# A change to a kernel

A Trainium2 kernel in raw Bass. Each change is traced through the code before it is run; then its result is given, and at the end why.

## The inputs

The reference program's inputs, by name, type and shape:

~~~text
L0_attn_inputs: float32 [16, 1024, 256]
L0_attn_ln1_scale: float32 [256]
L0_attn_ln1_bias: float32 [256]
L0_attn_wq: float32 [256, 16, 16]
L0_attn_wk: float32 [256, 16, 16]
L0_attn_wv: float32 [256, 16, 16]
L0_attn_wo: float32 [16, 16, 256]
L0_attn_ln2_scale: float32 [256]
L0_attn_ln2_bias: float32 [256]
L0_attn_w1: float32 [256, 1024]
L0_attn_b1: float32 [1024]
L0_attn_w2: float32 [1024, 256]
L0_attn_b2: float32 [256]
L0_ffn_weight: float32 [256, 256]
L0_ffn_bias: float32 [256]
L1_attn_Wq: float32 [256, 256]
L1_attn_Wk: float32 [256, 256]
L1_attn_Wv: float32 [256, 256]
L1_attn_Wb: float32 [256, 4]
L1_attn_conv_w_q: float32 [256, 4]
L1_attn_conv_w_k: float32 [256, 4]
L1_attn_conv_w_v: float32 [256, 4]
L1_attn_fir_short_w: float32 [4, 64, 5]
L1_attn_fir_long_w: float32 [4, 64, 64]
L1_attn_mlp_w1: float32 [272, 256]
L1_attn_mlp_b1: float32 [256]
L1_attn_mlp_w2: float32 [256, 4]
L1_attn_mlp_b2: float32 [4]
L1_attn_logit_temp: float32 [1]
L1_attn_conv_res_logit: float32 [4]
L1_attn_rms_w: float32 [64]
L1_attn_Wo: float32 [256, 256]
L1_ffn_scores: float32 [1024, 8]
L1_ffn_expert_weights: float32 [1024, 2]
L1_ffn_top_experts: int32 [1024, 2]
L1_ffn_w1: float32 [256, 2048]
L1_ffn_w2: float32 [2048, 256]
~~~

## The kernel

This version passes the check below. Parts that the changes do not touch are left out, as marked.

~~~python
from contextlib import ExitStack
import math
import concourse.bass as bass
import concourse.mybir as mybir
from concourse.alu_op_type import AluOpType as ALU
F32 = mybir.dt.float32
I32 = mybir.dt.int32
ACT = mybir.ActivationFunctionType
AX = mybir.AxisListType
P = 128
D = 256
C = D // P
SEQ = 1024
BANK = 512
BANKS = 8
# ... lines 16 to 21 left out
        for n, (stage, share) in enumerate(shares):
# ... lines 23 to 26 left out
def not_first(i, s, back):
    return s >= back or not isinstance(i, int) or i > 0
def run_pipelined(eng, order, iterations, stages, link=None, links=None, skip=None):
# ... lines 30 to 34 left out
        return sum(links_of(stage, s) for stage, s, late in order if late in parts)
# ... lines 36 to 38 left out
        for stage, s, late in order:
# ... lines 40 to 46 left out
    base = 0
# ... lines 48 to 59 left out
        self.base = base
        jobs = [(stage, s, late, job) for stage, s, late in order for job in jobs_of.get(stage, ())]
        self.turns = max(late for _, _, late in order)
        self.bank_of, self.rank, self.late, self.uses = {}, {}, {}, [0] * BANKS
        for n, (stage, s, late, job) in enumerate(jobs):
# ... lines 65 to 67 left out
    def bank(self, s, job):
        return self.bank_of[s, job]
    def free(self, i, s, job):
        b = self.bank_of[s, job]
        return (i + self.late[s, job]) * self.uses[b] + (self.base[b] + self.rank[s, job])
    def filled(self, i, s, job):
        return self.free(i, s, job) + 1
    def read(self, i, s, job):
        return self.free(i, s, job) + 1
    def after(self, iterations):
        return [base + (iterations + self.turns) * uses for base, uses in zip(self.base, self.uses)]
class Chain:
    def __init__(self, eng, sem):
        self.eng, self.sem, self.base, self.n = eng, sem, 0, 0
    def start(self, base):
        self.base, self.n = base, 0
    def mark(self, ins):
        ins.then_inc(self.sem, 1)
        self.n += 1
        return self.n
    def after(self, mark):
        self.eng.wait_ge(self.sem, self.base + mark)
# ... lines 90 to 93 left out
        self.full = [ctx.enter_context(nc.semaphore(f"bank_full{b}")) for b in range(BANKS)]
        self.read = [ctx.enter_context(nc.semaphore(f"bank_read{b}")) for b in range(BANKS)]
        self.count = [0] * BANKS
# ... lines 97 to 102 left out
    amax, scale, inv = q["amax"], q["scale"], q["inv"]
    rows = range(2)
# ... lines 105 to 141 left out
        ins = dve.tensor_tensor(blocks(dst[:, h]), tmp("r", h), scale[:, h, :, None].broadcast_to(wide), ALU.mult)
    return ins
QUANTISE_LINKS = 2 + 2 + 9 * 2
def constants(nc, ctx):
    def sb(name, shape):
        return ctx.enter_context(nc.sbuf_tensor(name, shape, F32))
    k = {
        "ident": sb("ident", [P, P]),
        "mirror": sb("mirror", [P, P]),
        "keep_causal": sb("keep_causal", [P, P]),
        "keep_below": sb("keep_below", [P, P]),
# ... lines 153 to 155 left out
    wrote = ctx.enter_context(nc.semaphore("constants_written"))
# ... lines 157 to 176 left out
def phase_a(nc, w, k, x, scratch, batches, banks):
    T = 2
    DEPTH = 3.5
    TOK = T * P
    STEPS = SEQ // TOK
    XS, OUTS = 4, 2
    H, DH = 16, 16
    HC = H // C
    STRIP = 2 * DH
    STRIPS = P // STRIP
    M = w["w1"].shape[1] // P
    FEATURE_EPS = 0.001
    TAPS = 4
    PER_BANK = BANK // TOK
    GELUS = M // PER_BANK
    shares = [("load", 8), ("ln1_stats", 2), ("ln1", 2), ("xnT", 2), ("qkv", 5), ("cum", 2), ("den", 3),
              ("phikT", 1), ("dS", 2), ("rdenT", 4), ("scores0", 5), ("scores1", 5), ("attn", 5), ("wo", 4),
              ("ln2_stats", 3), ("ln2", 3), ("x1nT", 3), ("mlp1", 9), ("mlp2", 8), ("lnA_stats", 3), ("lnA", 3),
              ("quant", 9), ("xdT", 2), ("ffn", 3), ("lnB_stats", 3), ("lnB", 3), ("xbT", 3), ("qkv1", 7),
              ("conv", 8), ("qkvT", 5)]
    order = pipelined(shares, STEPS, DEPTH)
    jobs_of = {
        "xnT": ["xnT"], "qkv": ["q", "k", "v"], "den": ["den"], "phikT": ["phikT"], "dS": ["dS"], "rdenT": ["rdenT"],
        "scores0": [f"scores0{r}" for r in range(STRIPS)], "scores1": [f"scores1{r}" for r in range(STRIPS)],
        "attn": ["attn"], "wo": ["wo"],
        "x1nT": ["x1nT"], "mlp1": [f"mlp1{j}" for j in range(GELUS)], "mlp2": ["mlp2"],
        "xdT": ["xdT"], "ffn": ["ffn"], "xbT": ["xbT"], "qkv1": ["raw0", "raw1", "raw2"],
        "qkvT": ["qkvT0", "qkvT1", "qkvT2"],
    }
    plan = PsumPlan(order, jobs_of, banks.count)
    x_v = x.rearrange("(n t p) d -> n p t d", t=T, p=P)
    out_v = {n: scratch[n].rearrange("(n t p) d -> n p t d", t=T, p=P) for n in ("xb", "q", "k", "v")}
    with ExitStack() as ctx:
        def sb(name, shape):
            return ctx.enter_context(nc.sbuf_tensor("a_" + name, shape, F32))
        def slots(name, shape, n):
            own = [sb(f"{name}{m}", shape) for m in range(n)]
            return [own[m % n] for m in range(STEPS)]
        def sem(name):
            return ctx.enter_context(nc.semaphore("a_" + name))
        def own_half(ap):
            return bass.AP(ap.tensor, ap.offset, [list(ap.ap[0]), [2 * STRIP, ap.shape[1] // 2], [STRIP + DH, 2], [1, DH]])
        psum = [ctx.enter_context(nc.psum_tensor(f"a_bank{b}", [P, BANK], F32)) for b in range(BANKS)]
        bank_full, bank_read = banks.full, banks.read
# ... lines 221 to 251 left out
        xb = slots("xb", [P, T, D], OUTS)
# ... lines 253 to 267 left out
        landed = sem("weights_landed")
# ... lines 269 to 277 left out
        made = sem("masks_made")
# ... lines 279 to 282 left out
            def _(sp):
                with nc.allow_non_contiguous_dma("weight columns, once"):
                    for dst, src in loads:
                        sp.dma_start(dst, src).then_inc(landed, 16)
                sp.wait_ge(landed, 16 * len(loads))
# ... lines 288 to 326 left out
            def _(pe):
                pe.wait_ge(w_turned, 1)
                for b in range(C):
                    for c in range(C):
                        ins = pe.transpose(psum[b][:, c * P:(c + 1) * P], ffn_dq[:, c, b * P:(b + 1) * P], k["ident"][:])
                ins.then_inc(w_turned, 1)
# ... lines 333 to 337 left out
        S = {n: sem(n) for n in names}
        x_in, xb_stored, qkv_stored = ([sem(f"{n}{m}") for m in range(count)] for n, count in (
            ("x_in", XS), ("xb_stored", OUTS), ("qkv_stored", OUTS)))
        def uses(i, s, n):
            return i * (STEPS // n) + s // n
        def seq(i, s):
            return i * STEPS + s + 1
        def back(i, s, n):
            return (i, s - n) if s >= n else (i - 1, s - n + STEPS)
        def alone(eng, sem_, value):
            eng.wait_ge(sem_, value)
            eng.sem_inc(S["waits_met"], 1)
        def in_sbuf(eng, i, s, job):
            eng.wait_ge(bank_read[plan.bank(s, job)], plan.read(i, s, job))
        def computed(eng, i, s, job):
            eng.wait_ge(bank_full[plan.bank(s, job)], plan.filled(i, s, job))
        def full(eng, i, s, job):
            computed(eng, i, s, job)
            return psum[plan.bank(s, job)]
        def freed(ins, s, job):
            ins.then_inc(bank_read[plan.bank(s, job)], 1)
# ... lines 359 to 362 left out
        block = ctx.enter_context(nc.Block())
        @block.sync
        def _(sp):
            def load(i, s):
                if not_first(i, s, STEPS):
                    alone(sp, bank_read[plan.bank(s, "mlp2")], plan.read(i - 1, s, "mlp2"))
                sp.dma_start(x_sb[s][:], x_v[i * STEPS + s]).then_inc(x_in[s % XS], 16)
# ... lines 370 to 422 left out
                def stage(i, s):
                    src = full(act, i, s, job)
                    for c in range(C):
                        ins = act.activation(dst[s][:, c], src[:, c * TOK:(c + 1) * TOK], ACT.Identity,
                                             scale=scale[:, c:c + 1], bias=bias[:, c:c + 1])
                    freed(ins, s, job)
                return stage
            def evacuate(job, dst):
                def stage(i, s):
                    src = full(act, i, s, job)
                    freed(act.activation(flat(dst[s][:]), src[:], ACT.Copy), s, job)
                return stage
# ... lines 435 to 454 left out
                        act.sem_inc(S["waits_met"], 1)
# ... lines 456 to 494 left out
        def _(dve):
# ... lines 496 to 546 left out
                                dve.sem_inc(S["waits_met"], 1)
# ... lines 548 to 554 left out
                def stage(i, s):
                    src = full(dve, i, s, job)
                    if other_ready is not None:
                        dve.wait_ge(other_ready, seq(i, s))
                    freed(dve.tensor_tensor(flat(dst[s][:]), src[:], flat(other[s][:]), ALU.add), s, job)
                    in_sbuf(dve, i, s, job)
# ... lines 561 to 567 left out
                    dve.sem_inc(S["waits_met"], 1)
# ... lines 569 to 602 left out
            links = {"quant": QUANTISE_LINKS, "conv": 3 * C * (TAPS - 2), "cum": C, "dS": [1] + [2] * (STEPS - 2) + [0],
# ... lines 604 to 607 left out
        def _(pe):
            ident = k["ident"]
            def open_bank(i, s, job, *read):
# ... lines 611 to 614 left out
                        pe.sem_inc(S["waits_met"], 1)
                pe.wait_ge(bank_read[banks_[-1]], plan.free(i, s, job))
                return psum[banks_[-1]]
            def fill(ins, s, job):
                ins.then_inc(bank_full[plan.bank(s, job)], 1)
# ... lines 620 to 753 left out
            def skip(i, s, stage):
                for job in jobs_of.get(stage, ()):
                    b = plan.bank(s, job)
                    open_bank(i, s, job)
                    pe.sem_inc(bank_full[b], 1)
                    pe.sem_inc(bank_read[b], 1)
            run_pipelined(pe, order, batches, stages, skip=skip)
    banks.count = plan.after(batches)
def phase_b(nc, w, k, scratch, batches, banks):
# ... lines 763 to 767 left out
    RING = 4
    TURNS = CH // QUAD // RING
    KINDS = [("long", w["fir_long"].shape[1], 64), ("short", w["fir_short"].shape[1], 32)]
    ROW = 2 * P
    plan = PsumPlan([("quad", u, 0) for u in range(RING)], {"quad": ["long", "short"]}, banks.count)
# ... lines 773 to 776 left out
    with ExitStack() as ctx:
        def sb(name, shape):
            return ctx.enter_context(nc.sbuf_tensor("b_" + name, shape, F32))
        def sem(name):
            return ctx.enter_context(nc.semaphore("b_" + name))
        psum = [ctx.enter_context(nc.psum_tensor(f"b_bank{b}", [P, BANK], F32)) for b in range(BANKS)]
# ... lines 783 to 787 left out
        rows = sb("rows", [P, len(KINDS), C, ROW])
        taps_in, rows_zeroed, rows_made, rows_out = sem("taps_in"), sem("rows_zeroed"), sem("rows_made"), sem("rows_out")
        with nc.Block() as block:
            @block.sync
            def _(sp):
# ... lines 793 to 798 left out
                sp.dma_start(padded[2 * D * ROW:2 * D * ROW + P].rearrange("(o k) -> o k", o=1),
                             rows[0:1, 0, 0, 0:P]).then_inc(rows_out, 16)
                sp.wait_ge(rows_out, 48)
            @block.vector
            def _(dve):
                dve.memset(rows[:], 0.0).then_inc(rows_zeroed, 1)
                dve.wait_ge(rows_zeroed, 1)
                dve.wait_ge(taps_in, 32)
                for kind, (n, taps_, _) in enumerate(KINDS):
                    ins = dve.tensor_copy(rows[:, kind, :, P - 1:P - 1 + taps_], taps[n][:, :, ::-1])
                ins.then_inc(rows_made, 1)
        v_in = sem("v_in")
        toeplitz_in = [sem(f"toeplitz_in{r}") for r in range(RING)]
        stored = {n: sem(f"stored_{n}") for n, _, _ in KINDS}
        waits_met = sem("waits_met")
        bank_full, bank_read, before = banks.full, banks.read, banks.count
        block = ctx.enter_context(nc.Block())
        def flips_of(b):
            return len(range(b, FLIPS, BANKS))
        def uses(b, i, g):
            return i + (min(g + 2, GROUPS) * flips_of(b) + before[b])
# ... lines 820 to 822 left out
        def _(sp):
            def load_v(g):
                if g:
                    b = (FLIPS - 1) % BANKS
                    sp.wait_ge(bank_full[b], flips_before(b, g - 1) + flips_of(b))
                sp.dma_start(v_raw[:], v_v[g]).then_inc(v_in, 16)
            load_v(0)
            for g in range(GROUPS):
                if g + 1 < GROUPS:
                    load_v(g + 1)
                with sp.Fori(g * TURNS, (g + 1) * TURNS) as i:
                    for u in range(RING):
                        b = plan.bank(u, "short")
                        sp.wait_ge(bank_full[b], uses(b, i, g))
                        sp.sem_inc(waits_met, 1)
# ... lines 838 to 844 left out
        def _(pe):
            def flip(g):
                pe.wait_ge(v_in, 16 * (g + 1))
                for n in range(FLIPS):
                    b = n % BANKS
                    pe.wait_ge(bank_read[b], flips_before(b, g) + n // BANKS)
                    ins = pe.matmul(psum[b][:], k["mirror"][:], v_raw[:].rearrange("p n c -> p (n c)")[:, n * BANK:(n + 1) * BANK],
                                    start=True, stop=True)
                    ins.then_inc(bank_full[b], 1)
            flip(0)
            for g in range(GROUPS):
                if g + 1 < GROUPS:
                    flip(g + 1)
                for b in range(min(FLIPS, BANKS)):
                    pe.wait_ge(bank_read[b], flips_before(b, g) + flips_of(b))
                with pe.Fori(g * TURNS, (g + 1) * TURNS) as i:
                    for u in range(RING):
                        pe.wait_ge(toeplitz_in[u], 32 * (i + 1))
                        for n, _, prev in KINDS:
                            b = plan.bank(u, n)
                            pe.wait_ge(bank_read[b], uses(b, i, g))
                            for j in range(QUAD):
                                channel = ((i - g * TURNS) * RING + u) * QUAD + j
                                src = v_sb[g % 2][:, :, bass.ds(channel, 1)]
                                dst = psum[b][:, j * NT:(j + 1) * NT]
# ... lines 870 to 875 left out
                            ins.then_inc(bank_full[b], 1)
        def take(eng, copy, name, g):
            for new in ([0, 1] if g == 0 else [g + 1] if g + 1 < GROUPS else []):
                for n in range(FLIPS):
                    b = n % BANKS
                    if b % 2 == [n for n, _, _ in KINDS].index(name):
                        eng.wait_ge(bank_full[b], flips_before(b, new) + n // BANKS + 1)
                        copy(v_sb[new % 2][:].rearrange("p n c -> p (n c)")[:, n * BANK:(n + 1) * BANK], psum[b][:])\
                            .then_inc(bank_read[b], 1)
            if g:
                eng.wait_ge(stored[name], 32 * g)
            with eng.Fori(g * TURNS, (g + 1) * TURNS) as i:
                for u in range(RING):
                    b = plan.bank(u, name)
                    eng.wait_ge(bank_full[b], uses(b, i, g) + 1)
                    channel = ((i - g * TURNS) * RING + u) * QUAD
                    copy(out_sb[name][:, :, bass.ds(channel, QUAD)],
                         psum[b][:, 0:QUAD * NT].rearrange("p (c n) -> p n c", c=QUAD)).then_inc(bank_read[b], 1)
        def store(eng, name, g):
            b = plan.bank(RING - 1, name)
            eng.wait_ge(bank_read[b], uses(b, (g + 1) * TURNS, g))
            for half in (slice(0, NT // 2), slice(NT // 2, NT)):
                eng.dma_start(out_v[name][g][:, half], out_sb[name][:, half]).then_inc(stored[name], 16)
        @block.scalar
        def _(act):
            for g in range(GROUPS):
                take(act, lambda dst, src: act.activation(dst, src, ACT.Copy), "long", g)
                store(act, "long", g)
            act.wait_ge(stored["long"], 32 * GROUPS)
        @block.vector
        def _(dve):
            for g in range(GROUPS):
                take(dve, dve.tensor_copy, "short", g)
        @block.gpsimd
        def _(pool):
            for g in range(GROUPS):
# ... lines 912 to 917 stand in the diff
    STEPS = LANES
    SLOTS = 8
    DEPTH = 7.4
    QKS, SRCS, OUTS = 4, 4, 4
    H, DH = 4, 64
    PAIRS = H // 2
    SRC = 4
    SHORT, LONG, DELTA, V = range(SRC)
    NSTAT = 4
    SIZES = [2 ** e for e in range(1, 7)]
    FLOOR = 0.08
    shares = [("load", 5), ("ssq", 2.24), ("norm", 2.05), ("turn_x", 0.19), ("turn_qk", 0.93), ("beta", 1.59),
              ("gram", 1.95), ("X1", 2.1), ("P2", 2.84), ("Q2", 2.25), ("X2", 2.28), ("P4", 0.71), ("Q4", 2.29),
              ("X4", 2.44), ("P8", 3.28), ("Q8", 0.43), ("X8", 3.42), ("P16", 2.15), ("Q16", 1.77), ("X16", 2.04),
# ... lines 932 to 935 left out
    order = pipelined(shares, STEPS, DEPTH)
    jobs_of = {"turn_x": ["xT"], "turn_qk": ["qkT"], "beta": ["beta"], "gram": ["KQ0", "KQ1", "AT"], "X1": ["XT1"],
               "u": ["u"], "o": ["o"], "dS": ["dS"], "statsT": ["statsT"], "pre": ["base", "pre0", "pre1"],
               "logits": ["logitsT", "logits"], "oT": ["oT"], "Wo": ["Wo"], "kS": ["kS"]}
    for size in SIZES:
        jobs_of |= {f"P{size}": [f"P{size}"], f"Q{size}": [f"Q{size}"], f"X{size}": [f"XT{size}"]}
    plan = PsumPlan(order, jobs_of, banks.count)
    def tiles(ap):
        return ap.rearrange("(l t p) d -> l t p d", l=LANES, p=P)
    in_v = {n: tiles(scratch[n]) for n in ("xb", "q", "k", "v", "short", "long")}
    y_v = tiles(out)
    xc_v = scratch["xc"].rearrange("(t p) d -> t p d", p=P)
    with ExitStack() as ctx:
        def sb(name, shape):
            return ctx.enter_context(nc.sbuf_tensor("c_" + name, shape, F32))
        def slots(name, shape, n=SLOTS):
            own = [sb(f"{name}{m}", shape) for m in range(n)]
            return [own[m % n] for m in range(SLOTS)]
        def sem(name):
            return ctx.enter_context(nc.semaphore("c_" + name))
        psum = [ctx.enter_context(nc.psum_tensor(f"c_bank{b}", [P, BANK], F32)) for b in range(BANKS)]
        Wo_sb = sb("Wo", [P, C, D])
        Wb_sb = sb("Wb", [P, C, P])
# ... lines 959 to 971 left out
        qk = slots("qk", [P, 2, D], QKS)
        x_b = slots("xb", [P, D])
        src = slots("src", [P, SRC, D], SRCS)
        squares = sb("squares", [P, 2, D])
# ... lines 976 to 978 left out
        qkT = slots("qkT", [P, 2, PAIRS, P], 4)
        own_T = slots("own_T", [P, PAIRS, 2, 2, P], 2)
        xT = slots("xT", [P, C, P])
        exp_b = slots("exp_b", [P, H])
        beta = slots("beta", [P, H])
        A = slots("A", [P, H, P], 2)
        AT = slots("AT", [P, H, P], 4)
        BT = slots("BT", [P, H, P], 4)
        X = slots("X", [P, H, P], 4)
# ... lines 988 to 997 left out
        base = slots("base", [P, C, P], 2)
# ... lines 999 to 1001 left out
        small = sb("small", [P, H])
        coef = slots("coef", [P, H, SRC])
# ... lines 1004 to 1011 left out
        on = [buffer[:].rearrange("p h d -> p (h d)") for buffer in z]
# ... lines 1013 to 1019 left out
        landed, zeroed, made, temp_ready, temp_exp = (sem(n) for n in (
            "weights_landed", "zeroed", "masks_made", "temp_ready", "temp_exp"))
        setup_chain = sem("setup_chain")
# ... lines 1023 to 1034 left out
        with nc.Block() as block:
# ... lines 1036 to 1045 left out
            def _(pool):
# ... lines 1047 to 1062 left out
                pool.affine_select(out=even, in_=even, compare_op=ALU.not_equal, fill=1.0, base=-1,
                                   pattern=[[-2, P // 2]], channel_multiplier=1)
                for n, size in enumerate(SIZES):
                    m = lower_half[:, n].rearrange("p (b k) -> p b k", k=size)
                    blocks = P // (2 * size)
                    pool.affine_select(out=m, in_=m, compare_op=ALU.is_ge, fill=0.0, base=-size,
                                       pattern=[[-2 * size, blocks], [0, size]], channel_multiplier=1).then_inc(made, 1)
                for n, size in enumerate(SIZES):
# ... lines 1071 to 1073 left out
                    ins = pool.affine_select(out=m, in_=m, compare_op=ALU.is_ge, fill=0.0, base=2 * size - 1,
                                             pattern=[[2 * size, blocks], [0, size]], channel_multiplier=-1)
# ... lines 1076 to 1078 left out
            def _(act):
                act.wait_ge(temp_ready, 1)
                act.activation(temp[:, 2:3], temp[:, 1:2], ACT.Exp, scale=-1.0).then_inc(temp_exp, 1)
                act.activation(res[:], res[:], ACT.Exp, scale=-1.0).then_inc(temp_exp, 1)
                act.wait_ge(temp_exp, 2)
                act.activation(temp[:, 3:4], temp[:, 2:3], ACT.Ln, bias=1.0).then_inc(temp_exp, 1)
# ... lines 1085 to 1105 left out
        bank_full, bank_read = banks.full, banks.read
        x_in, src_in, y_stored = ([sem(f"{n}{m}") for m in range(count)] for n, count in (
            ("x_in", QKS), ("src_in", SRCS), ("y_stored", OUTS)))
        xc_stored = sem("xc_stored")
        def seq(i, s):
            return i * STEPS + s + 1
        def uses(i, s, n):
            return i * (STEPS // n) + s // n
        def in_sbuf(eng, i, s, job):
            eng.wait_ge(bank_read[plan.bank(s, job)], plan.read(i, s, job))
        def full(eng, i, s, job):
            b = plan.bank(s, job)
            eng.wait_ge(bank_full[b], plan.filled(i, s, job))
            return psum[b]
# ... lines 1120 to 1125 left out
        def heads(ap, h=H):
            return ap.rearrange("p (h d) -> p h d", h=h)
        block = ctx.enter_context(nc.Block())
        @block.sync
        def _(sp):
            def alone(sem_, value):
                sp.wait_ge(sem_, value)
                sp.sem_inc(N["waits_met"], 1)
            def load(i, s):
                if not_first(i, s, SLOTS):
                    alone(N["y_ready"], seq(i, s) - SLOTS)
                if not_first(i, s, QKS):
                    alone(N["qkn_ready"], seq(i, s) - QKS)
                for dst, name in ((qk[s % SLOTS][:, 0], "q"), (qk[s % SLOTS][:, 1], "k"), (x_b[s % SLOTS][:], "xb")):
                    sp.dma_start(dst, in_v[name][s][i]).then_inc(x_in[s % QKS], 16)
# ... lines 1141 to 1156 left out
        def _(pool):
            def power(src_, dst, exponent, width, before, ready):
                def stage(i, s):
                    pool.wait_ge(before, seq(i, s))
                    pool.tensor_tensor(dst(s % SLOTS), src_(s % SLOTS), exponent[:, 0:width], ALU.pow).then_inc(ready, 1)
# ... lines 1162 to 1182 left out
            def exponent(i, s):
# ... lines 1184 to 1214 left out
        def _(act):
            def evacuate(i, s, job, dst, rows=P, **how):
                src_ = full(act, i, s, job)
                dst = dst.rearrange("p a b -> p (a b)")
                done_with(act.activation(dst, src_[0:rows, 0:dst.shape[1]], ACT.Copy, **how), s, job)
            def squares_of(i, s):
                act.wait_ge(x_in[s % QKS], 48 * (uses(i, s, QKS) + 1))
                if not_first(i, s, 1):
                    act.wait_ge(N["ssq_ready"], seq(i, s) - 1)
                act.activation(squares[:], qk[s % SLOTS][:], ACT.Square).then_inc(N["squares_ready"], 1)
            def second_blocks(i, s, size):
                src_ = full(act, i, s, f"XT{size}")
                def part(ap):
                    return ap.rearrange("p h (b two k) -> p h b two k", two=2, k=size)[:, :, :, 1]
                done_with(act.activation(part(XT[s % SLOTS][:]), part(heads(src_[:, 0:H * P])), ACT.Copy), s, f"XT{size}")
            def turn_qk(i, s):
                sl = s % SLOTS
                src_ = full(act, i, s, "qkT")
                for odd in range(2):
                    rows = slice(odd * DH, (odd + 1) * DH)
# ... lines 1235 to 1271 left out
                dve.tensor_scalar(ssq[s % SLOTS][:], ssq[s % SLOTS][:], 1e-12, None, ALU.add).then_inc(N["ssq_ready"], 1)
# ... lines 1273 to 1287 left out
                dve.tensor_tensor(X[sl][:], k["ident"][:, None, :].broadcast_to(wide), X[sl][:], ALU.subtract)\
                    .then_inc(N["X_ready"], 1)
            def keep_pairs(n, size):
                def stage(i, s):
                    src_ = full(dve, i, s, f"P{size}")
                    done_with(dve.tensor_tensor(
                        PX[s % SLOTS][:].rearrange("p h (b k) -> p h b k", k=size),
                        src_[:].rearrange("p (h b two k) -> p h b two k", h=H, two=2, k=size)[:, :, :, 0],
                        lower_half[:, n].rearrange("p (b k) -> p b k", k=size)[:, None].broadcast_to(
                            [P, H, P // 2 // size, size]), ALU.mult), s, f"P{size}")
# ... lines 1298 to 1372 left out
                dve.sem_inc(N["coef_ready"], 1)
# ... lines 1374 to 1394 left out
                    dve.sem_inc(N["waits_met"], 1)
# ... lines 1396 to 1425 left out
        def _(pe):
            ident = k["ident"]
            def open_bank(i, s, job):
                b = plan.bank(s, job)
                pe.wait_ge(bank_read[b], plan.free(i, s, job))
                return psum[b]
            def fill(ins, s, job):
                ins.then_inc(bank_full[plan.bank(s, job)], 1)
            def turn_x(i, s):
                dst = open_bank(i, s, "xT")
                pe.wait_ge(x_in[s % QKS], 48 * (uses(i, s, QKS) + 1))
                for c in range(C):
                    ins = pe.transpose(dst[:, c * P:(c + 1) * P], x_b[s % SLOTS][:, c * P:(c + 1) * P], ident[:])
                fill(ins, s, "xT")
# ... lines 1440 to 1463 left out
            def gram(i, s):
# ... lines 1465 to 1489 left out
                def stage(i, s):
                    in_sbuf(pe, i, s, f"P{size}")
                    pair = [PX[s % SLOTS][:, 2 * r:2 * r + 2].rearrange("p h k -> p (h k)") for r in range(PAIRS)]
                    per_head(i, s, f"Q{size}", lambda h: XT[s % SLOTS][:, h], lambda h: pair[h // 2], P)
                return stage
            def level_turn(size):
                def stage(i, s):
                    in_sbuf(pe, i, s, f"Q{size}")
                    turn_heads(i, s, f"XT{size}", X[s % SLOTS])
# ... lines 1499 to 1581 left out
            def skip(i, s, stage):
                for job in jobs_of.get(stage, ()):
                    b = plan.bank(s, job)
                    open_bank(i, s, job)
                    pe.sem_inc(bank_full[b], 1)
                    pe.sem_inc(bank_read[b], 1)
            run_pipelined(pe, order, TILES, stages, skip=skip)
    banks.count = plan.after(TILES)
def phase_d(nc, w, k, scratch, out, banks):
    TOK = w["expert_weights"].shape[0]
    T = TOK // P
    M = w["moe_w1"].shape[1] // P
    HALF = TOK // BANK
    PIECES = 4
    with ExitStack() as ctx:
        def sb(name, shape):
            return ctx.enter_context(nc.sbuf_tensor("d_" + name, shape, F32))
        def sem(name):
            return ctx.enter_context(nc.semaphore("d_" + name))
        psum = [ctx.enter_context(nc.psum_tensor(f"d_bank{b}", [P, BANK], F32)) for b in range(BANKS)]
# ... lines 1602 to 1606 left out
        xT = sb("xT", [P, C, TOK])
# ... lines 1608 to 1614 left out
        w1_in = [sem(f"w1_in{n}") for n in range(PIECES)]
        x_in, w2_in, stored, gain_ready, xs_ready, bn_ready, mv_ready, var_ready, rstd_ready, y_ready = (
            sem(n) for n in ("x_in", "w2_in", "stored", "gain_ready", "xs_ready", "bn_ready", "mv_ready",
                             "var_ready", "rstd_ready", "y_ready"))
        bank_full, bank_read = banks.full, banks.read
        jobs = [("xT", t) for t in range(T)] + [("hid", m, n) for m in range(M) for n in range(HALF)] + \
            [("y", t) for t in range(T)]
        bank = {job: j % BANKS for j, job in enumerate(jobs)}
        turn = {job: banks.count[j % BANKS] + j // BANKS for j, job in enumerate(jobs)}
        out_v = out[0:TOK].rearrange("(t p) d -> p t d", p=P)
        with nc.Block() as block:
            @block.sync
            def _(sp):
                sp.dma_start(x[:], scratch["xc"][0:TOK].rearrange("(t p) d -> p t d", p=P)).then_inc(x_in, 16)
                sp.dma_start(ew[:], w["expert_weights"].rearrange("(t p) k -> p t k", p=P)).then_inc(x_in, 16)
# ... lines 1630 to 1637 left out
            def _(pool):
                w2_v = w["moe_w2"].rearrange("(m p) n -> p m n", p=P)
                for n in range(PIECES):
                    rows = slice(n * M // PIECES, (n + 1) * M // PIECES)
                    pool.dma_start(w2[:, rows], w2_v[:, rows]).then_inc(w2_in, 16)
                pool.wait_ge(var_ready, 1)
                pool.tensor_tensor(rstd[:], var_eps[:], k["neg_half"][:, 0:T], ALU.pow).then_inc(rstd_ready, 1)
            def open_bank(pe, job):
                pe.wait_ge(bank_read[bank[job]], turn[job])
                return psum[bank[job]]
            def full(eng, job):
                eng.wait_ge(bank_full[bank[job]], turn[job] + 1)
                return psum[bank[job]]
            @block.tensor
            def _(pe):
                pe.wait_ge(x_in, 32)
                for t in range(T):
                    dst = open_bank(pe, ("xT", t))
                    for c in range(C):
                        ins = pe.transpose(dst[:, c * P:(c + 1) * P], x[:, t, c * P:(c + 1) * P], k["ident"][:])
                    ins.then_inc(bank_full[bank["xT", t]], 1)
                for m in range(M):
                    if m % (M // PIECES) == 0:
                        pe.wait_ge(w1_in[m // (M // PIECES)], 16)
                    for n in range(HALF):
                        dst = open_bank(pe, ("hid", m, n))
                        if m == 0:
                            for t in range(n * BANK // P, (n + 1) * BANK // P):
                                pe.wait_ge(bank_read[bank["xT", t]], turn["xT", t] + 1)
                        for c in range(C):
                            ins = pe.matmul(dst[:, :], w1[:, c, m * P:(m + 1) * P], xT[:, c, n * BANK:(n + 1) * BANK],
                                            start=(c == 0), stop=(c == C - 1))
                        ins.then_inc(bank_full[bank["hid", m, n]], 1)
                pe.wait_ge(w2_in, 16 * PIECES)
                for m in range(max(0, M - BANKS // HALF), M):
                    for n in range(HALF):
                        pe.wait_ge(bank_read[bank["hid", m, n]], turn["hid", m, n] + 1)
                for t in range(T):
                    dst = open_bank(pe, ("y", t))
# ... lines 1677 to 1679 left out
                    ins.then_inc(bank_full[bank["y", t]], 1)
            @block.scalar
            def _(act):
                for m in range(M):
                    for n in range(HALF):
                        job = ("hid", m, n)
                        act.activation(hid[:, m, n * BANK:(n + 1) * BANK], full(act, job)[:], ACT.Gelu_apprx_tanh)\
                            .then_inc(bank_read[bank[job]], 1)
            @block.vector
            def _(dve):
                dve.wait_ge(x_in, 32)
                dve.tensor_tensor(gain[:], ew[:, :, 0], ew[:, :, 1], ALU.add).then_inc(gain_ready, 1)
                for t in range(T):
                    dve.tensor_copy(xT[:, :, t * P:(t + 1) * P],
                                    full(dve, ("xT", t))[:, 0:C * P].rearrange("p (c n) -> p c n", c=C))\
                        .then_inc(bank_read[bank["xT", t]], 1)
                dve.wait_ge(gain_ready, 1)
                for t in range(T):
                    dve.scalar_tensor_tensor(xs[:, t], full(dve, ("y", t))[:, 0:D], gain[:, t:t + 1], x[:, t], ALU.mult,
# ... lines 1699 to 1702 left out
                    dve.wait_ge(bn_ready, t + 1)
                    dve.bn_aggr(mean_var[:, t], bn[:, t]).then_inc(mv_ready, 1)
                dve.wait_ge(mv_ready, T)
                dve.tensor_scalar(var_eps[:], mean_var[:, :, 1], 1e-5, None, ALU.add).then_inc(var_ready, 1)
                dve.wait_ge(rstd_ready, 1)
                for t in range(T):
                    ins = dve.tensor_scalar(y[:, t], xs[:, t], mean_var[:, t, 0:1], rstd[:, t:t + 1], ALU.subtract,
                                            ALU.mult)
                ins.then_inc(y_ready, 1)
def build(nc, w, out):
    x = w["x"].rearrange("b s d -> (b s) d")
    batches = w["x"].shape[0]
    tokens = batches * SEQ
# ... lines 1716 to 1721 stand in the diff
        k = constants(nc, ctx)
# ... lines 1723 to 1728 stand in the diff
    "x": "L0_attn_inputs", "ln1_scale": "L0_attn_ln1_scale", "ln1_bias": "L0_attn_ln1_bias",
    "wq": "L0_attn_wq", "wk": "L0_attn_wk", "wv": "L0_attn_wv", "wo": "L0_attn_wo",
    "ln2_scale": "L0_attn_ln2_scale", "ln2_bias": "L0_attn_ln2_bias",
    "w1": "L0_attn_w1", "b1": "L0_attn_b1", "w2": "L0_attn_w2", "b2": "L0_attn_b2",
    "ffn_weight": "L0_ffn_weight", "ffn_bias": "L0_ffn_bias",
    "Wq": "L1_attn_Wq", "Wk": "L1_attn_Wk", "Wv": "L1_attn_Wv", "Wb": "L1_attn_Wb",
    "conv_q": "L1_attn_conv_w_q", "conv_k": "L1_attn_conv_w_k", "conv_v": "L1_attn_conv_w_v",
    "fir_short": "L1_attn_fir_short_w", "fir_long": "L1_attn_fir_long_w",
    "gate_w1": "L1_attn_mlp_w1", "gate_b1": "L1_attn_mlp_b1", "gate_w2": "L1_attn_mlp_w2",
    "gate_b2": "L1_attn_mlp_b2", "logit_temp": "L1_attn_logit_temp", "conv_res": "L1_attn_conv_res_logit",
    "rms_w": "L1_attn_rms_w", "Wo": "L1_attn_Wo",
    "expert_weights": "L1_ffn_expert_weights", "moe_w1": "L1_ffn_w1", "moe_w2": "L1_ffn_w2",
}
_SHAPES = {"wq": (256, 256), "wk": (256, 256), "wv": (256, 256), "wo": (256, 256),
           "fir_short": (256, 5), "fir_long": (256, 64)}
def kernel(**inputs):
# ... lines 1745 to 1750 left out
    for name, source in _INS.items():
        a = _np.ascontiguousarray(inputs[source])
        a = a.reshape(_SHAPES.get(name, a.shape))
        arrays[f"in_{name}"] = a
        w[name] = nc.dram_tensor(f"in_{name}", a.shape, _mybir.dt.from_np(a.dtype), kind="ExternalInput").ap()
    shape = arrays["in_x"].shape
    out = nc.dram_tensor("out_0", shape, _mybir.dt.float32, kind="ExternalOutput").ap()
# ... lines 1758 to 1760 left out
~~~

## The check

Each version is built for the chip and then run in the instruction-level simulator with its race detector on. The run must end, and the outputs must be finite and agree with the reference within bounds. A version can fail by a data race, a semaphore race, a deadlock, NaN or inf, wrong values, a read of memory that it has not written, or a refusal by the build. The simulator fills memory that was never written with NaN and refuses most reads of bytes that still belong to an earlier tile.

## Change 1, to the kernel above

~~~diff
--- before.py
+++ after.py
@@ -912,6 +912,266 @@
                 store(pool, "short", g)
             pool.wait_ge(stored["short"], 32 * GROUPS)
     banks.count = [before[b] + GROUPS * (flips_of(b) + TURNS) for b in range(BANKS)]
+CUT = 32
+def more_scratch(nc, tokens):
+    shapes = {"coef": (tokens, 12), "below": (tokens // P, P // CUT * 4 * CUT * CUT),
+              "inverse": (tokens // P, P // CUT * 4 * CUT * CUT)}
+    return {n: nc.dram_tensor("scratch_" + n, shape, F32, kind="Internal").ap() for n, shape in shapes.items()}
+def phase_i(nc, w, k, scratch, batches, banks):
+    STEPS = 16
+    DEPTH = 28
+    ITERATIONS = batches * SEQ // P // STEPS
+    SLOTS = 4
+    H, DH = 4, 64
+    PAIRS = H // 2
+    BLOCKS = P // CUT
+    SETS = STEPS * H * BLOCKS // P
+    SIDE = CUT * CUT
+    shares = [("load", 2.0), ("squares", 1.0), ("xT", 0.3), ("beta", 0.5), ("powers", 1.0), ("scale", 1.0), ("kT", 0.5),
+              ("gram", 1.5), ("keep", 18.0), ("gather", 1.0), ("inverse", 1.2)]
+    order = pipelined(shares, STEPS, DEPTH)
+    jobs_of = {"xT": ["xT"], "beta": ["beta"], "kT": ["kT"], "gram": ["G0", "G1"]}
+    plan = PsumPlan(order, jobs_of, banks.count)
+    steps_of = [[0]] + [[2 * s - 1, 2 * s] for s in range(1, STEPS)]
+    def tiles(ap):
+        return ap.rearrange("(n p) d -> n p d", p=P)
+    in_v = {n: tiles(scratch[n]) for n in ("xb", "q", "k", "coef")}
+    below_v = scratch["below"].rearrange("n (h p j) -> n p h j", h=H, j=CUT)
+    sets_v = {n: scratch[n].rearrange("(i g n) (q m) -> i (n q) g m", g=SETS, n=STEPS // SETS, m=SIDE)
+              for n in ("below", "inverse")}
+    with ExitStack() as ctx:
+        def sb(name, shape):
+            return ctx.enter_context(nc.sbuf_tensor("i_" + name, shape, F32))
+        def slots(name, shape, n=SLOTS):
+            own = [sb(f"{name}{m}", shape) for m in range(n)]
+            return [own[m % n] for m in range(STEPS)]
+        def sem(name):
+            return ctx.enter_context(nc.semaphore("i_" + name))
+        psum = [ctx.enter_context(nc.psum_tensor(f"i_bank{b}", [P, BANK], F32)) for b in range(BANKS)]
+        bank_full, bank_read = banks.full, banks.read
+        Wb_sb = sb("Wb", [P, C, H])
+        exponent = sb("exponent", [P, 3, H])
+        keep_block = sb("keep_block", [P, CUT])
+        unit = sb("unit", [P, CUT, CUT])
+        qk = slots("qk", [P, 2, D])
+        x_b = slots("xb", [P, D])
+        xT = slots("xT", [P, C, P])
+        squares = slots("squares", [P, 2, D], 2)
+        base = slots("base", [P, 3, H])
+        coef = slots("coef", [P, 3, H])
+        kn = slots("kn", [P, D])
+        kT = slots("kT", [P, PAIRS, P])
+        below = slots("below", [P, H, CUT])
+        A = sb("A", [P, SETS, CUT, CUT])
+        T = sb("T", [P, SETS, CUT, CUT])
+        product = [sb(f"product{g}", [P, SIDE // 2]) for g in range(SETS)]
+        landed, made = sem("weights_landed"), sem("masks_made")
+        with nc.Block() as block:
+            @block.sync
+            def _(sp):
+                with nc.allow_non_contiguous_dma("small columns, once"):
+                    sp.dma_start(Wb_sb[:], w["Wb"].rearrange("(c p) n -> p c n", p=P)).then_inc(landed, 16)
+                sp.wait_ge(landed, 16)
+            @block.gpsimd
+            def _(pool):
+                pool.memset(exponent[:, 0:2], -0.5)
+                pool.memset(exponent[:, 2], 0.5)
+                pool.memset(unit[:], 0.0).then_inc(made, 1)
+                pool.wait_ge(made, 1)
+                pool.affine_select(out=unit[:], in_=unit[:], compare_op=ALU.not_equal, fill=1.0, base=0,
+                                   pattern=[[1, CUT], [-1, CUT]], channel_multiplier=0)
+            @block.vector
+            def _(dve):
+                for b in range(BLOCKS):
+                    rows = slice(b * CUT, (b + 1) * CUT)
+                    dve.tensor_copy(keep_block[rows], k["keep_below"][rows, rows])
+        names = ["squares_ready", "ssq_ready", "coef_ready", "kn_ready", "below_ready", "sets_in", "coef_stored",
+                 "inverse_ready", "inverse_stored", "dve_chain", "pool_chain", "waits_met"]
+        S = {n: sem(n) for n in names}
+        x_in, below_stored = ([sem(f"{n}{m}") for m in range(SLOTS)] for n in ("x_in", "below_stored"))
+        def seq(i, s):
+            return i * STEPS + s + 1
+        def uses(i, s, n):
+            return i * (STEPS // n) + s // n
+        def in_sbuf(eng, i, s, job):
+            eng.wait_ge(bank_read[plan.bank(s, job)], plan.read(i, s, job))
+        def full(eng, i, s, job):
+            eng.wait_ge(bank_full[plan.bank(s, job)], plan.filled(i, s, job))
+            return psum[plan.bank(s, job)]
+        def freed(ins, s, job):
+            ins.then_inc(bank_read[plan.bank(s, job)], 1)
+        def heads(ap, h=H):
+            return ap.rearrange("p (h d) -> p h d", h=h)
+        block = ctx.enter_context(nc.Block())
+        @block.sync
+        def _(sp):
+            def alone(sem_, value):
+                sp.wait_ge(sem_, value)
+                sp.sem_inc(S["waits_met"], 1)
+            def load(i, s):
+                if not_first(i, s, SLOTS):
+                    alone(S["kn_ready"], seq(i, s) - SLOTS)
+                    back = (i, s - SLOTS) if s >= SLOTS else (i - 1, s - SLOTS + STEPS)
+                    alone(bank_read[plan.bank(back[1], "xT")], plan.read(*back, "xT"))
+                for dst, name in ((qk[s][:, 0], "q"), (qk[s][:, 1], "k"), (x_b[s][:], "xb")):
+                    sp.dma_start(dst, in_v[name][i * STEPS + s]).then_inc(x_in[s % SLOTS], 16)
+            def store_coef(i, s):
+                alone(S["coef_ready"], seq(i, s))
+                sp.dma_start(in_v["coef"][i * STEPS + s], coef[s][:].rearrange("p n h -> p (n h)"))\
+                  .then_inc(S["coef_stored"], 16)
+            def store_below(i, s):
+                alone(S["below_ready"], seq(i, s))
+                sp.dma_start(below_v[i * STEPS + s], below[s][:]).then_inc(below_stored[s % SLOTS], 16)
+            def gather(i, s):
+                if s != 0:
+                    return
+                if not_first(i, s, STEPS):
+                    alone(S["inverse_ready"], i)
+                for m in range(SLOTS):
+                    alone(below_stored[m], 16 * (STEPS // SLOTS) * (i + 1))
+                sp.dma_start(A[:].rearrange("p g a b -> p g (a b)"), sets_v["below"][i]).then_inc(S["sets_in"], 16)
+            def store_inverse(i, s):
+                if s == STEPS - 1:
+                    alone(S["inverse_ready"], i + 1)
+                    sp.dma_start(sets_v["inverse"][i], T[:].rearrange("p g a b -> p g (a b)"))\
+                      .then_inc(S["inverse_stored"], 16)
+            run_pipelined(sp, order, ITERATIONS, {"load": load, "scale": store_coef, "keep": store_below,
+                                                  "gather": gather, "inverse": store_inverse})
+            sp.wait_ge(S["coef_stored"], 16 * ITERATIONS * STEPS)
+            sp.wait_ge(S["inverse_stored"], 16 * ITERATIONS)
+        @block.gpsimd
+        def _(pool):
+            def powers(i, s):
+                pool.wait_ge(S["ssq_ready"], seq(i, s))
+                in_sbuf(pool, i, s, "beta")
+                if not_first(i, s, SLOTS):
+                    pool.wait_ge(S["coef_stored"], 16 * (seq(i, s) - SLOTS))
+                link(pool.tensor_tensor(coef[s][:], base[s][:], exponent[:], ALU.pow))
+                link(pool.tensor_tensor(coef[s][:, 1], coef[s][:, 1], coef[s][:, 2], ALU.mult))
+                pool.sem_inc(S["coef_ready"], 1)
+            def scale(i, s):
+                pool.tensor_tensor(heads(kn[s][:]), heads(qk[s][:, 1]), coef[s][:, 1, :, None].broadcast_to([P, H, DH]),
+                                   ALU.mult).then_inc(S["kn_ready"], 1)
+            link = Chain(pool, S["pool_chain"])
+            run_pipelined(pool, order, ITERATIONS, {"powers": powers, "scale": scale}, link, {"powers": 2})
+        @block.scalar
+        def _(act):
+            def squares_of(i, s):
+                act.wait_ge(x_in[s % SLOTS], 48 * (uses(i, s, SLOTS) + 1))
+                if not_first(i, s, 2):
+                    act.wait_ge(S["ssq_ready"], seq(i, s) - 2)
+                act.activation(squares[s][:], qk[s][:], ACT.Square).then_inc(S["squares_ready"], 1)
+            def evacuate(job, dst):
+                def stage(i, s):
+                    src = full(act, i, s, job)
+                    freed(act.activation(dst[s][:].rearrange("p a b -> p (a b)"), src[:, 0:2 * P], ACT.Copy), s, job)
+                return stage
+            def beta(i, s):
+                if not_first(i, s, SLOTS):
+                    act.wait_ge(S["coef_ready"], seq(i, s) - SLOTS)
+                src = full(act, i, s, "beta")
+                freed(act.activation(base[s][:, 2], src[:, 0:H], ACT.Sigmoid), s, "beta")
+            run_pipelined(act, order, ITERATIONS, {"squares": squares_of, "xT": evacuate("xT", xT), "beta": beta,
+                                                   "kT": evacuate("kT", kT)})
+        @block.vector
+        def _(dve):
+            def sums(i, s):
+                dve.wait_ge(S["squares_ready"], seq(i, s))
+                if not_first(i, s, SLOTS):
+                    dve.wait_ge(S["coef_ready"], seq(i, s) - SLOTS)
+                both = base[s][:, 0:2].rearrange("p n h -> p (n h)")
+                link(dve.tensor_reduce(both, squares[s][:].rearrange("p n (h d) -> p (n h) d", h=H), AX.X, ALU.add))
+                dve.tensor_scalar(both, both, 1e-12, None, ALU.add).then_inc(S["ssq_ready"], 1)
+            def keep(i, s):
+                if not_first(i, s, SLOTS):
+                    dve.wait_ge(below_stored[s % SLOTS], 16 * uses(i, s, SLOTS))
+                for o in range(2):
+                    src = full(dve, i, s, f"G{o}")
+                    ins = dve.tensor_tensor(below[s][:].rearrange("p (r o) j -> p o r j", o=2)[:, o],
+                                            src[:, 0:PAIRS * CUT].rearrange("p (r j) -> p r j", r=PAIRS),
+                                            keep_block[:, None, :].broadcast_to([P, PAIRS, CUT]), ALU.mult)
+                    freed(ins, s, f"G{o}")
+                in_sbuf(dve, i, s, "G1")
+                dve.sem_inc(S["below_ready"], 1)
+            def invert(i, s):
+                if s == 0:
+                    dve.wait_ge(S["sets_in"], 16 * (i + 1))
+                    if not_first(i, s, STEPS):
+                        dve.wait_ge(S["inverse_stored"], 16 * i)
+                    for g in range(SETS):
+                        ins = dve.tensor_tensor(T[:, g].rearrange("p c r -> p r c"), unit[:], A[:, g], ALU.subtract)
+                    link(ins)
+                    return
+                for j in steps_of[s]:
+                    below_j = slice(j + 1, CUT)
+                    m = [0] * SETS
+                    for g in range(SETS):
+                        shape = [P, CUT - 1 - j, j]
+                        part = product[g][:, 0:shape[1] * j].rearrange("p (r c) -> p r c", c=j)
+                        m[g] = link.mark(dve.tensor_tensor(
+                            part, A[:, g, below_j, j:j + 1].broadcast_to(shape),
+                            T[:, g, 0:j, j:j + 1].rearrange("p c o -> p o c").broadcast_to(shape), ALU.mult))
+                    for g in range(SETS):
+                        rest = T[:, g, 0:j, below_j].rearrange("p c r -> p r c")
+                        part = product[g][:, 0:(CUT - 1 - j) * j].rearrange("p (r c) -> p r c", c=j)
+                        link.after(m[g])
+                        ins = dve.tensor_tensor(rest, rest, part, ALU.subtract)
+                        if g == SETS - 1 and j < CUT - 2:
+                            link(ins)
+                if s == STEPS - 1:
+                    ins.then_inc(S["inverse_ready"], 1)
+            links = {"squares": 1, "inverse": [1] + [2 * (SETS + 1)] * (STEPS - 2) + [2 * (SETS + 1) - 1]}
+            link = Chain(dve, S["dve_chain"])
+            run_pipelined(dve, order, ITERATIONS, {"squares": sums, "keep": keep, "inverse": invert}, link, links)
+        @block.tensor
+        def _(pe):
+            ident = k["ident"]
+            def open_bank(i, s, job, *read):
+                b = plan.bank(s, job)
+                for j in read:
+                    in_sbuf(pe, i, s, j)
+                    if plan.bank(s, j) == b:
+                        pe.sem_inc(S["waits_met"], 1)
+                pe.wait_ge(bank_read[b], plan.free(i, s, job))
+                return psum[b]
+            def fill(ins, s, job):
+                ins.then_inc(bank_full[plan.bank(s, job)], 1)
+            def turn_x(i, s):
+                dst = open_bank(i, s, "xT")
+                pe.wait_ge(x_in[s % SLOTS], 48 * (uses(i, s, SLOTS) + 1))
+                for c in range(C):
+                    ins = pe.transpose(dst[:, c * P:(c + 1) * P], x_b[s][:, c * P:(c + 1) * P], ident[:])
+                fill(ins, s, "xT")
+            def beta(i, s):
+                dst = open_bank(i, s, "beta", "xT")
+                for c in range(C):
+                    ins = pe.matmul(dst[:, 0:H], xT[s][:, c], Wb_sb[:, c], start=(c == 0), stop=(c == C - 1))
+                fill(ins, s, "beta")
+            def turn_k(i, s):
+                dst = open_bank(i, s, "kT")
+                pe.wait_ge(S["kn_ready"], seq(i, s))
+                for r in range(PAIRS):
+                    ins = pe.transpose(dst[:, r * P:(r + 1) * P], kn[s][:, r * P:(r + 1) * P], ident[:])
+                fill(ins, s, "kT")
+            def gram(i, s):
+                dst = [open_bank(i, s, "G0", "kT"), open_bank(i, s, "G1")]
+                pe.sem_inc(S["waits_met"], 1)
+                for r in range(PAIRS):
+                    for b in range(BLOCKS):
+                        block_ = slice(b * CUT, (b + 1) * CUT)
+                        for o in range(2):
+                            keys = kT[s][o * DH:(o + 1) * DH, r, block_]
+                            ins = pe.matmul(dst[o][block_, r * CUT:(r + 1) * CUT], keys, keys, start=True, stop=True)
+                            if r == PAIRS - 1 and b == BLOCKS - 1:
+                                fill(ins, s, f"G{o}")
+            def skip(i, s, stage):
+                for job in jobs_of.get(stage, ()):
+                    b = plan.bank(s, job)
+                    open_bank(i, s, job)
+                    pe.sem_inc(bank_full[b], 1)
+                    pe.sem_inc(bank_read[b], 1)
+            run_pipelined(pe, order, ITERATIONS, {"xT": turn_x, "beta": beta, "kT": turn_k, "gram": gram}, skip=skip)
+    banks.count = plan.after(ITERATIONS)
 def phase_c(nc, w, k, scratch, out, batches, banks):
     TILES = SEQ // P
     LANES = batches
@@ -1716,6 +1976,7 @@
     out = out.rearrange("b s d -> (b s) d")
     scratch = {n: nc.dram_tensor("scratch_" + n, (tokens, D), F32, kind="Internal").ap()
                for n in ("xb", "q", "k", "v", "short", "long")}
+    scratch |= more_scratch(nc, tokens)
     scratch["xc"] = nc.dram_tensor("scratch_xc", (SEQ, D), F32, kind="Internal").ap()
     scratch["filters"] = nc.dram_tensor("scratch_filters", (2 * D * 2 * P + P,), F32, kind="Internal").ap()
     with ExitStack() as ctx:
@@ -1723,6 +1984,7 @@
         banks = Banks(nc, ctx)
         phase_a(nc, w, k, x, scratch, batches, banks)
         phase_b(nc, w, k, scratch, batches, banks)
+        phase_i(nc, w, k, scratch, batches, banks)
         phase_c(nc, w, k, scratch, out, batches, banks)
         phase_d(nc, w, k, scratch, out, banks)
 _INS = {
~~~

### Trace

1. Hunks in order.
 - Hunk 1 adds `CUT = 32`, `more_scratch` (DRAM `coef`, `below`, `inverse`) and `phase_i`, with `i_` SBUF tensors, eight `i_bank` PSUM tensors, 12 named semaphores, four `x_in`, four `below_stored`, and `landed` and `made`. It also moves `banks.count`.
 - Hunk 2 adds the scratch tensors to the dictionary.
 - Hunk 3 calls `phase_i` between `phase_b` and `phase_c`.

2. Shapes. `SETS` = 16·4·4/128 = 2. One `below` row holds 4·4·1024 = 16384 floats, equal to (h p j) = 4·128·32. In `sets_v`, n = 8 and q = 16, so (n q) = 128 partitions. The n step of 16384 is 16 q steps of 1024, so the merge is exact. `A` is [128, 2, 1024], which matches. `product` holds 512 floats, and (31-j)·j peaks at 240. These fit.

3. Stage times. The shares add up to 28.0, equal to `DEPTH`, so one share unit is one step. The body of `pipelined` is left out. If a share is the distance from a stage to the next, the starts are load 0, squares 2, xT 3, beta 3.3, powers 3.8, scale 4.8, kT 5.8, gram 6.3, keep 7.8, gather 25.8 and inverse 26.8. Does `gather` at s=0 come after the store of s=15? That store is at 7.8+15 = 22.8, before 25.8, so on these times the order holds.

4. Loads. `load(i,s)` waits on `kn_ready` of s-4 and on the read of the `xT` bank of s-4. Could `squares` still be reading `qk`? `kn_ready` follows `powers`, which waits on `ssq_ready`, which follows `squares_ready`. `x_b` is read by the transposes whose bank has then been read. Three DMAs share `x_in[s % 4]`. Their wait is 48·(uses+1), and the next load into that slot follows those consumers, so no foreign count enters.

5. Deadlock of SP at time s: it needs scale(s-4), at s+0.8. That needs powers(s-4) at s-0.2, which needs store_coef(s-8), issued at s-3.2, and beta(s-4) at s-0.7. None needs load(s). The tied powers(s-3) needs only load(s-3), already issued. This closes.

6. `kn[s]` is written by `scale` with no direct wait for turn_k(s-4). Is that a race? turn_k(s-4) is on PE at s+1.8 and beta(s) at s+3.3. The TensorE page says matmuls complete in program order. `in_sbuf(pool, i, s, "beta")` therefore implies that those transposes are done. `xT[s]` is ordered by beta(s-4) at s-0.7 before xT(s) at s+3, and `kT[s]` by gram(s-4) at s+2.3 before kT(s) at s+5.8.

7. `base[s]`: both writers, `sums` and `beta`, wait on `coef_ready` of s-4, which Pool increments after its second link. `squares` has two slots, and its writer waits on `ssq_ready` of s-2. Those reuses are guarded.

8. Gram: K is 64 rows at partition 0 or 64, and the output is 32 rows at 0, 32, 64 or 96. The two row tiles go to different jobs, `G0` and `G1`. They are opened together, so their banks must differ under the plan, whose assignment lines are left out. Every matmul is a closed `start=True, stop=True` group, so clearing bits for r=1 leaves the r=0 data. Head 2r+o matches `(r o)` in `keep`.

9. `below_stored[m]`: is it shared in flight? Before gather(i) at 25.8, SP has issued the store for (i+1, 0) at 23.8. Yet keep(i+1, 0) first waits for 16·4(i+1) on `below_stored[0]`, so that store can be issued only after all earlier ones on that semaphore have landed. The gather wait has the same value, 64(i+1), and is met by known increments.

10. `coef_stored` is one semaphore for all slots. The lines are:
 - `sp.dma_start(in_v["coef"][i * STEPS + s], ...).then_inc(S["coef_stored"], 16)`;
 - `pool.wait_ge(S["coef_stored"], 16 * (seq(i, s) - SLOTS))`.
 Take i=0. powers(0) to powers(3) have no wait on it. `coef_ready` reaches 1, 2, 3 and 4, and SP issues stores 0, 1, 2 and 3. Each waits only on `coef_ready` and never on the previous store. powers(4) waits for 16·(5-4) = 16, meant as "store 0 has landed, `coef[0]` may be overwritten".

11. Can store 1 supply part of that 16? Between the two stores SP runs other stages, such as `load(5)`, with waits on `kn_ready` and the `xT` bank. `kn_ready` of step 1 depends on Pool arithmetic for step 1, not on store 0 landing. So stores 0 and 1 may both be in flight. Each posts up to 16 separate +1s. On `coef_stored` alone, 12 from store 0 and 4 from store 1 would make the same 16, while engines still read `coef[0]` for store 0. The Trainium skill's DMA page gives this case: two DMAs sharing a semaphore, with an early completion of the later one filling the count; completion is not FIFO per issuing engine.

12. Middle trip, i=1, s=6: seq = 23 and the wait is 304, meaning stores 1 to 19. Steps 20 to 22 may have been stored already, since their `powers` waited only for 16·16 to 16·18. Their increments count too. Does another Pool wait close it? None does by its own count: `ssq_ready` and the `beta` bank are not store counts, and `scale` has no DMA wait; what the `beta` wait carries of SP's later loads is not traced here. The same shared count is used on every later step. The closing SP wait for 16·ITERATIONS·STEPS needs the full total and is sound.

13. `sets_in` and `inverse_stored`: gather(i) waits for `inverse_ready` of i, which DVE gives after consuming `sets_in` of 16·i, so only one gather is in flight. The inverse store is re-armed only after `inverse_stored` of 16·i was met at invert(i, 0). Both are single-flight.

14. Links of `inverse`: s=0 uses 1. A middle s has two j, each with 2 marks and 1 link, so 6 = 2·(SETS+1). s=15 has j = 29 and 30, and j=30 has no link, so 5. The constants agree. The recurrence is X[r,c] = -A[r,c] - ΣA[r,j]X[j,c], with T stored as (c, r), and the link after the last set orders the next column's reads. `powers` has 2 links and `squares` has 1.

15. Phase hand-over: `banks.count = plan.after(ITERATIONS)`, and the skipped turns increment full and read. Phase C does not read the new scratch, so the outputs would stay as before. Every `exponent` entry and every row of `keep_block` is written in the setup block.

16. Forecast. Values, shapes, links and order appear sound. The one open fault is the shared `coef_stored`: increments of different stores can meet a wait on it. It is present in the semaphore structure whatever the arithmetic. The resulting overwrite of `coef` during a store is a possible consequence and ranks behind it. A semaphore race is the expected first report.

Verdict before the run: it fails with a semaphore race (chance of passing: 14 in 100).

### Result

The version failed with a semaphore race.

~~~text
SemaphoreRace: Pool (I-9064) waits for semaphore $175 i_coef_stored >= 1984, which can be met by SP (I-8394) (incremented it to 1984) and also by SP (I-8408) (incremented it to 2016): on hardware the wait may pass after either.
~~~

## Trying a fix

Steps 10 to 12 found it: `i_coef_stored` counts stores from four slots. The message's Pool wait of 1984 is 16·124, so `seq` is 128. SP's increment to 1984 is the intended one, and its increment to 2016 belongs to a count two stores later, already allowed in flight.

~~~diff
--- before.py
+++ after.py
@@ -986,8 +986,9 @@
                     rows = slice(b * CUT, (b + 1) * CUT)
                     dve.tensor_copy(keep_block[rows], k["keep_below"][rows, rows])
-        names = ["squares_ready", "ssq_ready", "coef_ready", "kn_ready", "below_ready", "sets_in", "coef_stored",
+        names = ["squares_ready", "ssq_ready", "coef_ready", "kn_ready", "below_ready", "sets_in",
                  "inverse_ready", "inverse_stored", "dve_chain", "pool_chain", "waits_met"]
         S = {n: sem(n) for n in names}
-        x_in, below_stored = ([sem(f"{n}{m}") for m in range(SLOTS)] for n in ("x_in", "below_stored"))
+        x_in, below_stored, coef_stored = ([sem(f"{n}{m}") for m in range(SLOTS)] for n in (
+            "x_in", "below_stored", "coef_stored"))
         def seq(i, s):
             return i * STEPS + s + 1
@@ -1019,5 +1020,5 @@
                 alone(S["coef_ready"], seq(i, s))
                 sp.dma_start(in_v["coef"][i * STEPS + s], coef[s][:].rearrange("p n h -> p (n h)"))\
-                  .then_inc(S["coef_stored"], 16)
+                  .then_inc(coef_stored[s % SLOTS], 16)
             def store_below(i, s):
                 alone(S["below_ready"], seq(i, s))
@@ -1038,5 +1039,6 @@
             run_pipelined(sp, order, ITERATIONS, {"load": load, "scale": store_coef, "keep": store_below,
                                                   "gather": gather, "inverse": store_inverse})
-            sp.wait_ge(S["coef_stored"], 16 * ITERATIONS * STEPS)
+            for m in range(SLOTS):
+                sp.wait_ge(coef_stored[m], 16 * ITERATIONS * (STEPS // SLOTS))
             sp.wait_ge(S["inverse_stored"], 16 * ITERATIONS)
         @block.gpsimd
@@ -1046,5 +1048,5 @@
                 in_sbuf(pool, i, s, "beta")
                 if not_first(i, s, SLOTS):
-                    pool.wait_ge(S["coef_stored"], 16 * (seq(i, s) - SLOTS))
+                    pool.wait_ge(coef_stored[s % SLOTS], 16 * uses(i, s, SLOTS))
                 link(pool.tensor_tensor(coef[s][:], base[s][:], exponent[:], ALU.pow))
                 link(pool.tensor_tensor(coef[s][:, 1], coef[s][:, 1], coef[s][:, 2], ALU.mult))
~~~

Each slot now has its own count. The next store on it follows `coef_ready`, which Pool gives only after its wait for the slot's earlier store, so no uncounted increment can meet the wait. `uses(i, s, SLOTS)` counts exactly those earlier stores, and the closing waits total the same stores. Three more semaphores are needed. `below_stored` already works this way. The remaining risk is a fault in the new phase that the first report hid. Chance of passing: 82 in 100.

The patched version passed the check.

The pass confirms that the race on `i_coef_stored` is gone and that the new counts and closing waits meet the check; the patched version was not run on a chip. The patch cures the fault: each slot's stores now have their own count. No stage of the change is given up; three more semaphores are used.

## Why change 1 failed

The deciding rule is in the Trainium skill's DMA page: two DMAs in flight on one semaphore can fill each other's count, so each in-flight slot needs its own. Before the change there was no `phase_i` and no coefficient store to guard; `phase_a` makes one semaphore per slot for its stores, as the line that creates `xb_stored` and `qkv_stored` shows.

By the same page a chip would be exposed too: `pool.tensor_tensor(coef[s][:], ...)` could overwrite bytes a store still reads. The damage would lie in scratch `coef`, which no printed line reads back. That was not run.

The trace in hindsight. The trace's forecast was right, by the right cause. Steps 10 and 11 found the shared count, and step 12's sum is right (304 = 16·19), though the wait that the message names is neither of theirs but that of `seq` 128.

Step 5 is false in one place: powers(s-3) "needs only load(s-3), already issued". In the failing version it also waits for `16 * (seq(i, s) - SLOTS)` on `coef_stored`, hence on store_coef(s-7), issued at s-2.2 on the trace's own times. That store is earlier too, so no cycle follows.

Step 3, and with it the times in steps 5, 6 and 9, rested on the left-out body of `pipelined`, and step 8 on the left-out bank assignment. The patched version keeps both, as well as `below_stored`, `sets_in` and `inverse_stored`, so the check raises nothing against them there.

To carry over. When several DMAs increment one semaphore, look at each wait for the increments that it does not count. Such an increment is safe if it is ordered after the wait, or after the increments that the wait counts. If it is ordered after neither, the count does not show which DMA has landed.
